# A change to a kernel

A Trainium2 kernel in Tile. Each change is traced through the code before it is run; then its result is given, and at the end why.

## The inputs

From the reference program:

~~~python
kernel_name = 'mk_cond_seq_d2_seqx_r2_ed7e4c'
~~~

The reference program's inputs, by name, type and shape:

~~~text
x: float32 [128, 128, 1024]
itok_B_1_2: int32 [128]
L0_cond_W_down: float32 [3, 1024, 512]
L0_cond_b_down: float32 [3, 512]
L0_cond_W_up: float32 [3, 512, 1024]
L0_cond_b_up: float32 [3, 1024]
L0_cond_gamma: float32 [3, 1024]
L0_cond_beta: float32 [3, 1024]
L1_cond_W_down: float32 [3, 1024, 512]
L1_cond_b_down: float32 [3, 512]
L1_cond_W_up: float32 [3, 512, 1024]
L1_cond_b_up: float32 [3, 1024]
L1_cond_ln_w: float32 [3, 1024]
L1_cond_ln_b: float32 [3, 1024]
~~~

## The kernel

This version passes the check below.

~~~python
import heapq
import itertools
from contextlib import ExitStack
import concourse.bass as bass
import concourse.tile as tile
from concourse import mybir
from concourse.bass import ds, ts
from concourse._compat import with_exitstack
F32 = mybir.dt.float32
I32 = mybir.dt.int32
AF = mybir.ActivationFunctionType
ALU = mybir.AluOpType
ENG = mybir.EngineType
AX = mybir.AxisListType
P = 128
SQ = 32
NQ = P // SQ
LN_EPS = 1e-05
@with_exitstack
def kernel_body(
    ctx: ExitStack,
    tc: tile.TileContext,
    x: bass.AP,
    itok: bass.AP,
    layers: list,
    out: bass.AP,
):
    nc = tc.nc
    B, S, H = x.shape
    R, _, K = layers[0][0].shape
    assert S == P and B == P and H == 2 * K and R == 3
    NPAIR = (B - R + 1) // 2
    W = H
    FIRST = ["B11", "B21", "T3", "B22", "T1", "T2", "T4"]
    ORDER = ["B11", "B21", "T2", "T1", "T3", "B22", "T4"]
    const = ctx.enter_context(tc.tile_pool(name="const", bufs=1))
    wpool = ctx.enter_context(tc.tile_pool(name="weights", bufs=1))
    work = ctx.enter_context(tc.tile_pool(name="work", bufs=2))
    small = ctx.enter_context(tc.tile_pool(name="small", bufs=3))
    psum = ctx.enter_context(tc.tile_pool(name="psum", bufs=2, space=bass.MemoryType.PSUM))
    dram = ctx.enter_context(tc.tile_pool(name="mid", bufs=1, space=bass.MemoryType.DRAM))
    NI = NPAIR + 1
    hd = [dram.tile([2, S, K], F32, tag=f"hd{n}", name=f"hd{n}") for n in range(NI)]
    mid = [dram.tile([2, S, H], F32, tag=f"mid{n}", name=f"mid{n}") for n in range(NI)]
    scratch = {
        (layer, up): {
            t: dram.tile([P, R, W], F32, tag=f"{t}_{layer}{up}", name=f"{t}_{layer}{up}")
            for t in ("T1", "T2", "T3", "T4")
        }
        for layer in range(2)
        for up in (0, 1)
    }
    def flat(tag, bufs, name, size=2048):
        return work.tile([P, size], F32, tag=tag, name=name, bufs=bufs)
    def block_rows(layer, up, name, q, r):
        w = layers[layer][2 if up else 0]
        rows, cols = w.shape[1] // NQ, w.shape[2] // 2
        k, n = int(name[1]) - 1, int(name[2]) - 1
        src = w[r, ds(q * rows + k * rows // 2, rows // 2), ts(n, cols)]
        return src.rearrange("(j i) c -> i j c", i=SQ)
    def load_block(dst, layer, up, name, roles):
        cols = layers[layer][2 if up else 0].shape[2] // 2
        for q in range(NQ):
            for k, r in enumerate(roles):
                nc.sync.dma_start(
                    dst[ts(q, SQ), k].rearrange("p (j c) -> p j c", c=cols),
                    block_rows(layer, up, name, q, r),
                )
    def weight_tile(name):
        return wpool.tile([P, R, W], F32, tag="w", name=name, bufs=8)
    def table(v, tag):
        t = wpool.tile([P, R, H], F32, tag=tag, name=tag)[:, :, 0 : v.shape[1]]
        nc.scalar.dma_start(t, v.rearrange("(o r) n -> o r n", o=1).to_broadcast((P, R, v.shape[1])))
        return t
    def bias_table(v, tag):
        n = v.shape[1] // 2
        t = table(v, tag)
        nc.vector.tensor_tensor(t[:, :, n:], t[:, :, n:], t[:, :, 0:n], ALU.subtract)
        return t
    def first_weights():
        t = {}
        for name in ("B11", "B21", "B12", "B22"):
            t[name] = weight_tile(name + "_00")
            load_block(t[name], 0, 0, name, range(R))
        return t
    def first_sums(t):
        for name in ("T1", "T2", "T4"):
            t[name] = weight_tile(name + "_00")
        for r in range(R):
            nc.vector.tensor_tensor(t["T1"][:, r], t["B12"][:, r], t["B11"][:, r], ALU.subtract)
            nc.vector.tensor_tensor(t["T2"][:, r], t["B22"][:, r], t["T1"][:, r], ALU.subtract)
        for r in range(R):
            nc.vector.tensor_tensor(t["B12"][:, r], t["B22"][:, r], t["B12"][:, r], ALU.subtract)
            nc.vector.tensor_tensor(t["T4"][:, r], t["B21"][:, r], t["T2"][:, r], ALU.subtract)
        t["T3"] = t.pop("B12")
    def load_later(layer, up, r):
        u = wpool.tile([P, 3, W], F32, tag="bu", name="sums_u")
        v = wpool.tile([P, 3, W], F32, tag="gamma", name="sums_v")
        for k, name in enumerate(("B11", "B12", "B22")):
            load_block(u[:, k : k + 1], layer, up, name, [r])
        load_block(v[:, 0:1], layer, up, "B21", [r])
        return u, v
    def later_sums(layer, up, r, u, v):
        nc.vector.tensor_tensor(v[:, 1], u[:, 1], u[:, 0], ALU.subtract)
        nc.vector.tensor_tensor(v[:, 2], u[:, 2], v[:, 1], ALU.subtract)
        nc.vector.tensor_tensor(u[:, 1], u[:, 2], u[:, 1], ALU.subtract)
        nc.vector.tensor_tensor(v[:, 0], v[:, 0], v[:, 2], ALU.subtract)
        for name, src in (("T1", v[:, 1]), ("T2", v[:, 2]), ("T3", u[:, 1]), ("T4", v[:, 0])):
            nc.sync.dma_start(scratch[layer, up][name][:, r], src)
    def load_weight(t, layer, up, name):
        t[name] = weight_tile(f"{name}_{layer}{up}")
        if name[0] == "B":
            load_block(t[name], layer, up, name, range(R))
        else:
            nc.sync.dma_start(t[name], scratch[layer, up][name])
    area = flat("s", 3, "sorting", 1792)
    used = [0]
    def f32(shape, name):
        n = 1
        for k in shape[1:]:
            n *= k
        piece = area[:, used[0] : used[0] + n]
        used[0] += n
        assert used[0] <= 1152
        if len(shape) == 3:
            piece = piece.rearrange("p (a b) -> p a b", b=shape[2])
        return piece
    def clamped(raw, shape, name):
        low = f32(shape, name)
        nc.vector.tensor_scalar(low, raw, float(-R), float(R - 1), ALU.max, ALU.min)
        wrap = f32(shape, name)
        nc.vector.tensor_scalar(wrap, low, 0.0, float(R), ALU.is_lt, ALU.mult)
        nc.vector.tensor_tensor(low, low, wrap, ALU.add)
        return low
    raw_row = const.tile([P, B], I32, name="raw_row")
    nc.sync.dma_start(raw_row, itok.rearrange("(o b) -> o b", o=1).to_broadcast((P, B)))
    raw_col = const.tile([P, 1], I32, name="raw_col")
    nc.sync.dma_start(raw_col, itok.rearrange("(b o) -> b o", o=1))
    weights = first_weights()
    iota_i = const.tile([P, B], I32, name="iota_i")
    nc.gpsimd.iota(iota_i, [[1, B]], base=0, channel_multiplier=0)
    iota_c = const.tile([P, 1], I32, name="iota_c")
    nc.gpsimd.iota(iota_c, [[0, 1]], base=0, channel_multiplier=1)
    iota_row, iota_col = f32([P, B], "iota_row"), f32([P, 1], "iota_col")
    nc.vector.tensor_copy(iota_row, iota_i)
    nc.vector.tensor_copy(iota_col, iota_c)
    mhalf = const.tile([P, 2], F32, name="mhalf")
    nc.vector.memset(mhalf, -0.5)
    eps = const.tile([P, 1], F32, name="eps")
    nc.vector.memset(eps, LN_EPS)
    role_row = clamped(raw_row, [P, B], "role_row")
    role_col = clamped(raw_col, [P, 1], "role_col")
    eq, lower = f32([P, B], "eq"), f32([P, B], "lower")
    nc.vector.tensor_scalar(eq, role_row, role_col, None, ALU.is_equal)
    nc.vector.tensor_scalar(lower, iota_row, iota_col, None, ALU.is_lt)
    nc.vector.tensor_tensor(lower, lower, eq, ALU.mult)
    rank = f32([P, 1], "rank")
    nc.vector.tensor_reduce(rank, lower, AX.X, ALU.add)
    count = f32([P, R], "count")
    hit = f32([P, B], "hit")
    for r in range(R):
        nc.vector.tensor_scalar(hit, role_row, float(r), None, ALU.is_equal)
        nc.vector.tensor_reduce(count[:, r : r + 1], hit, AX.X, ALU.add)
    count_i = const.tile([P, R], I32, name="count_i")
    nc.vector.tensor_copy(count_i, count)
    odd_i = const.tile([P, R], I32, name="odd_i")
    nc.vector.tensor_scalar(odd_i, count_i, 1, None, ALU.bitwise_and)
    odd, even = f32([P, R], "odd"), f32([P, R], "even")
    nc.vector.tensor_copy(odd, odd_i)
    nc.vector.tensor_tensor(even, count, odd, ALU.subtract)
    own = f32([P, 3], "own")
    nc.vector.memset(own, 0.0)
    pref = f32([P, R, 3], "pref")
    nc.vector.memset(pref, 0.0)
    sel = f32([P, R], "sel")
    for r in range(R):
        nc.vector.tensor_copy(pref[:, r, 0:1], even[:, r : r + 1])
        if r:
            nc.vector.tensor_tensor(
                pref[:, r, 1:2], pref[:, r - 1, 1:2], even[:, r - 1 : r], ALU.add
            )
            nc.vector.tensor_tensor(
                pref[:, r, 2:3], pref[:, r - 1, 2:3], odd[:, r - 1 : r], ALU.add
            )
        nc.vector.tensor_scalar(sel[:, r : r + 1], role_col, float(r), None, ALU.is_equal)
        nc.vector.scalar_tensor_tensor(
            own, pref[:, r], sel[:, r : r + 1], own, ALU.mult, ALU.add
        )
    slot, left, move = f32([P, 1], "slot"), f32([P, 1], "left"), f32([P, 1], "move")
    nc.vector.tensor_tensor(slot, own[:, 1:2], rank, ALU.add)
    nc.vector.tensor_tensor(left, rank, own[:, 0:1], ALU.is_ge)
    nc.vector.scalar_tensor_tensor(
        move, own[:, 2:3], float(B - R + 1), slot, ALU.add, ALU.subtract
    )
    nc.vector.scalar_tensor_tensor(slot, move, left, slot, ALU.mult, ALU.add)
    onehot = f32([P, B], "onehot")
    nc.vector.tensor_scalar(onehot, iota_row, slot, None, ALU.is_equal)
    def gathered(col, name):
        wide = f32([P, SQ], name + "_wide")
        nc.vector.tensor_copy(wide, col.to_broadcast((P, SQ)))
        ps = psum.tile([P, 512], F32, tag="a", name=name + "_ps", bufs=2)
        nc.tensor.matmul(ps[0:SQ, 0:B], wide, onehot, start=True, stop=True)
        t = const.tile([1, B], I32, name=name)
        nc.vector.tensor_copy(t, ps[0:1, 0:B])
        return t
    zero = area[:, 1152:1792]
    nc.gpsimd.memset(zero, 0.0)
    for t in ("b", "e"):
        for k in range(3):
            ps = psum.tile([P, 512], F32, tag=t, name=f"{t}_{k}", bufs=3)
            nc.tensor.matmul(ps, zero[:, 0:P], zero[:, P:640], start=True, stop=True)
    perm = gathered(iota_col, "perm")
    role = gathered(role_col, "role")
    def reg(t, s, engines, top):
        return nc.values_load(
            t[0:1, s : s + 1],
            engines=engines,
            min_val=0,
            max_val=top,
            skip_runtime_bounds_check_because="computed on the chip, always in this range",
        )
    def roles(n, engines):
        if n < NPAIR:
            r = reg(role, 2 * n, engines, R - 1)
            return [r, r]
        return [reg(role, 2 * n + s, engines, R - 1) for s in range(2)]
    def samples(n, engine):
        return [reg(perm, 2 * n + s, [engine], B - 1) for s in range(2)]
    def quartered(t, srcs):
        for s, src in enumerate(srcs):
            n = src.shape[-1] // NQ
            for q in range(NQ):
                nc.sync.dma_start(
                    t[s][ts(q, SQ)], src[:, ts(q, n)].rearrange("(a t) c -> t a c", t=SQ)
                )
    def x_of(layer, n, engine):
        if layer:
            return [mid[n][s] for s in range(2)]
        return [x[ds(i, 1)].rearrange("o s h -> (o s) h") for i in samples(n, engine)]
    def winograd_sums(dst, a):
        half = a.shape[2] // 2
        a11, a12, a21, a22 = (a[:, i, ts(k, half)] for i in range(2) for k in range(2))
        nc.gpsimd.tensor_tensor(dst[:, 1], a11, a21, ALU.subtract)
        nc.gpsimd.tensor_tensor(a21, a21, a22, ALU.add)
        nc.gpsimd.tensor_tensor(dst[:, 0], a21, a11, ALU.subtract)
        nc.gpsimd.tensor_tensor(dst[:, 2], a12, dst[:, 0], ALU.subtract)
    def product(ps, a, w, r, cols, start=False):
        n = a.shape[1]
        for j in range(n):
            nc.tensor.matmul(
                ps[:, 0:cols],
                a[:, j],
                w[:, ds(r, 1), ts(j, cols)],
                start=start and j == 0,
                stop=j == n - 1,
                skip_group_check=True,
            )
    BANKS = {"b": 3, "a": 2, "e": 3}
    def bank(t, tag):
        return psum.tile([P, 512], F32, tag=t, name=f"{t}{tag}", bufs=BANKS[t])
    def seeded(t, tag, bias, r, cols):
        ps = bank(t, tag)
        k = "be".index(t)
        nc.scalar.copy(ps[:, 0:cols], bias[:, ds(r, 1), ts(k, cols)].rearrange("p o n -> p (o n)"))
        return ps
    def item_products(item, cols):
        n, a, w, rr, sums = item.n, item.a, item.w, item.rr, item.sums
        half = a.shape[2] // 2
        A = lambda i, k: a[:, i, ts(k, half)]
        ps = {}
        seed = lambda t, key, r: ps.update({key: seeded(t, item.tag, item.bias, r, cols)})
        if n < NPAIR:
            r = rr[0]
            def s1():
                product(ps["b"], A(0, 0), w["B11"], r, cols)
                item.begin(0, 0, ps["b"])
            def s2():
                ps["a"] = bank("a", item.tag)
                product(ps["a"], A(0, 1), w["B21"], r, cols, True)
                item.end(0, 0, ps["a"])
            def s3():
                product(ps["b"], sums[:, 0], w["T2"], r, cols)
                item.begin(0, 1, ps["b"])
            def s4():
                product(ps["e"], A(1, 0), w["T1"], r, cols)
                item.begin(1, 1, ps["e"])
            def s5():
                product(ps["b"], sums[:, 1], w["T3"], r, cols)
                item.end(1, 1, ps["b"])
            def s6():
                product(ps["e"], sums[:, 2], w["B22"], r, cols)
                item.end(0, 1, ps["e"])
            def s7():
                product(ps["b"], A(1, 1), w["T4"], r, cols)
                item.whole(1, 0, ps["b"])
            steps = [(2 * i, f) for i, f in enumerate((s1, s2, s3, s4, s5, s6, s7))]
            return steps + [(-4, lambda: seed("b", "b", r)), (1.5, lambda: seed("e", "e", r))]
        def left_over(s):
            r = rr[s]
            def t1():
                product(ps[s, "b"], A(s, 0), w["B11"], r, cols)
                item.begin(s, 1, ps[s, "b"])
                product(ps[s, "b"], A(s, 1), w["B21"], r, cols)
                item.whole(s, 0, ps[s, "b"])
            def t2():
                product(ps[s, "e"], A(s, 0), w["T1"], r, cols)
                product(ps[s, "e"], A(s, 1), w["B22"], r, cols)
                item.end(s, 1, ps[s, "e"])
            return [
                (6 * s - 4, lambda: seed("b", (s, "b"), r)),
                (6 * s - 1, lambda: seed("e", (s, "e"), r)),
                (6 * s, t1),
                (6 * s + 3, t2),
            ]
        return left_over(0) + left_over(1)
    class Down:
        LOAD, REST, PREPARE = -11.9, -11.8, -8.8
        def __init__(self, layer, n, w, tables):
            self.layer, self.n, self.w, self.bias = layer, n, w, tables[0]
            self.tag = f"d{layer}_{n}"
        def load(self):
            self.xq = [
                flat("q", 4, f"xq{self.tag}_{s}", H).rearrange("p (a c) -> p a c", a=NQ)
                for s in range(2)
            ]
            quartered(self.xq, x_of(self.layer, self.n, ENG.SP))
        def load_rest(self):
            pass
        def prepare(self):
            self.a = flat("t", 3, "xT" + self.tag).rearrange("p (s j c) -> p s j c", s=2, c=P)
            for s in range(2):
                nc.vector.transpose(
                    self.a[:, s].rearrange("p j (a t) -> p j a t", t=SQ),
                    self.xq[s].rearrange("p a (j i) -> p j a i", i=SQ),
                )
            self.sums = None
            if self.n < NPAIR:
                self.sums = flat("s", 3, "S" + self.tag, 1792)[:, 0:1536].rearrange(
                    "p (m j c) -> p m j c", m=3, c=P
                )
                winograd_sums(self.sums, self.a)
            self.rr = roles(self.n, [ENG.PE, ENG.Activation])
        def products(self):
            return [(0 if self.n < NPAIR else -0.5, self.first)] + item_products(self, K // 2)
        def first(self):
            self.h = flat("h", 2, "h" + self.tag, K * 2).rearrange("p (s n) -> p s n", s=2)
        def part(self, s, k):
            return self.h[:, s, ts(k, K // 2)]
        def begin(self, s, k, ps):
            nc.scalar.copy(self.part(s, k), ps[:, 0 : K // 2])
        def end(self, s, k, ps):
            y = self.part(s, k)
            nc.vector.tensor_tensor(y, ps[:, 0 : K // 2], y, ALU.add)
            nc.scalar.activation(y, y, AF.Gelu)
        def whole(self, s, k, ps):
            nc.scalar.activation(self.part(s, k), ps[:, 0 : K // 2], AF.Gelu)
        def finish(self):
            at = 12.5
            return [(at, lambda: nc.scalar.dma_start(hd[self.n].rearrange("s p n -> p s n"), self.h))]
    class Up:
        LOAD, REST, PREPARE = -11.5, -7, -5.5
        def __init__(self, layer, n, w, tables):
            self.layer, self.n, self.w, self.tables = layer, n, w, tables
            self.bias = tables[0]
            self.tag = f"u{layer}_{n}"
        def load(self):
            self.hq = flat("q", 4, "hq" + self.tag, H).rearrange(
                "p (s a c) -> p s a c", s=2, a=NQ
            )
            quartered([self.hq[:, s] for s in range(2)], [hd[self.n][s] for s in range(2)])
        def load_rest(self):
            self.x = flat("t", 3, "x" + self.tag).rearrange("p (s n) -> p s n", s=2)
            for s, src in enumerate(x_of(self.layer, self.n, ENG.SP)):
                nc.sync.dma_start(self.x[:, s], src)
        def prepare(self):
            both = flat("s", 3, "hT" + self.tag, 1792)
            self.a = both[:, 0:1024].rearrange("p (s j c) -> p s j c", s=2, c=P)
            for s in range(2):
                nc.vector.transpose(
                    self.a[:, s].rearrange("p j (a t) -> p j a t", t=SQ),
                    self.hq[:, s].rearrange("p a (j i) -> p j a i", i=SQ),
                )
            self.sums = None
            if self.n < NPAIR:
                self.sums = both[:, 1024:1792].rearrange("p (m j c) -> p m j c", m=3, c=P)
                winograd_sums(self.sums, self.a)
            self.rr = roles(self.n, [ENG.PE, ENG.DVE, ENG.Pool, ENG.Activation])
            self.stat = small.tile([P, 2, 2], F32, tag="stat", name="stat" + self.tag)
        def products(self):
            return item_products(self, H // 2)
        def part(self, s, k):
            return self.x[:, s, ts(k, H // 2)]
        def begin(self, s, k, ps):
            y = self.part(s, k)
            nc.vector.tensor_tensor(y, ps, y, ALU.add)
        def end(self, s, k, ps):
            y = self.part(s, k)
            nc.vector.scalar_tensor_tensor(
                y, ps, 1.0, y, ALU.mult, ALU.add, accum_out=self.stat[:, s, k : k + 1]
            )
        whole = end
        def finish(self):
            steps = []
            for s in range(2):
                t = (10.4 if self.n < NPAIR else 6 * s + 3.4) if s == 0 else 12.4
                one = lambda n: small.tile([P, 2], F32, tag=n, name=n + self.tag, bufs=6)
                box = {}
                row = lambda k, s=s: self.tables[k][:, ds(self.rr[s], 1), :].rearrange(
                    "p o n -> p (o n)"
                )
                def squares(s=s, box=box, one=one):
                    part, box["m"], box["v"] = one("part"), one("mean"), one("var")
                    nc.scalar.mul(part, self.stat[:, s], -1.0 / H)
                    m, v = box["m"][:, 0:1], box["v"][:, 0:1]
                    nc.scalar.activation(m, part[:, 0:1], AF.Identity, bias=part[:, 1:2])
                    box["o"] = flat("q", 4, f"o{self.tag}_{s}", H)
                    nc.scalar.activation(box["o"], self.x[:, s], AF.Square, bias=m, accum_out=v)
                    nc.scalar.activation(v, v, AF.Identity, bias=eps, scale=1.0 / H)
                    nc.gpsimd.tensor_tensor(v, v, mhalf[:, 0:1], ALU.pow)
                def scaled(s=s, box=box, row=row):
                    nc.vector.scalar_tensor_tensor(
                        box["o"], self.x[:, s], box["m"][:, 0:1], row(1), ALU.add, ALU.mult
                    )
                def stored(s=s, box=box, row=row):
                    o, v = box["o"], box["v"][:, 0:1]
                    if s == 0:
                        nc.scalar.mul(o, o, v)
                        nc.gpsimd.tensor_tensor(o, o, row(2), ALU.add)
                    else:
                        nc.vector.scalar_tensor_tensor(o, o, v, row(2), ALU.mult, ALU.add)
                    if self.layer == 0:
                        dst = mid[self.n][s]
                    else:
                        i = reg(perm, 2 * self.n + s, [ENG.SP], B - 1)
                        dst = out[ds(i, 1)].rearrange("o s h -> (o s) h")
                    nc.sync.dma_start(dst, o)
                steps += [(t, squares), (t + 1.3, scaled), (t + 3.1, stored)]
            return steps
    SLOTS = 7
    events = []
    count_ = itertools.count()
    def at(time, step):
        heapq.heappush(events, (time, next(count_), step))
    bd = [bias_table(layers[0][1], "beta")]
    first_sums(weights)
    state = {(0, 0): (weights, bd)}
    later = [(layer, up, r) for layer, up in ((0, 1), (1, 0), (1, 1)) for r in range(R)]
    phases = [(0, 0), (0, 1), (1, 0), (1, 1)]
    def begin(ph):
        layer, up = ph
        v = layers[layer]
        if up:
            state[ph] = ({}, [bias_table(v[3], "bu"), table(v[4], "gamma")])
        else:
            state[ph] = ({}, [bias_table(v[1], "bu")])
    def move_bias(ph):
        state[ph] = (state[ph][0], [bias_table(layers[ph[0]][1], "beta")])
    def make(ph, n, box):
        layer, up = ph
        box["item"] = (Up if up else Down)(layer, n, *state[ph])
    sequence = list(range(NPAIR // 2)) + [NPAIR] + list(range(NPAIR // 2, NPAIR))
    for k, ph in enumerate(phases):
        for m, n in enumerate(sequence):
            base = SLOTS * (k * NI + m)
            box = {}
            kind = Up if ph[1] else Down
            at(base + kind.LOAD, lambda ph=ph, n=n, box=box: (make(ph, n, box), box["item"].load()))
            at(base + kind.REST, lambda box=box: box["item"].load_rest())
            def go(box=box, base=base):
                item = box["item"]
                item.prepare()
                for time, step in item.products() + item.finish():
                    at(base + time, step)
            at(base + kind.PREPARE, go)
            if ph == (1, 0) and m == NI // 2:
                at(base, lambda: move_bias((1, 0)))
        if k + 1 < len(phases):
            nxt = phases[k + 1]
            at(base - 2 * SLOTS, lambda nxt=nxt: begin(nxt))
            if nxt[1]:
                end = base + 2 * SLOTS - 1
                at(end, lambda nxt=nxt: state[nxt][1].append(table(layers[nxt[0]][5], "beta")))
            names = FIRST if k == 0 else ORDER
            for i, name in enumerate(ORDER):
                free = 2 * ORDER.index(names[i - 1]) if i else -SLOTS
                at(base + free + 0.75, lambda nxt=nxt, name=name: load_weight(state[nxt][0], *nxt, name))
    for i, job in enumerate(later):
        uv = []
        at(SLOTS * (4 + 2 * i) + 0.25, lambda job=job, uv=uv: uv.extend(load_later(*job)))
        at(SLOTS * (5 + 2 * i) + 0.25, lambda job=job, uv=uv: later_sums(*job, *uv))
    while events:
        heapq.heappop(events)[2]()
_INS = [
    "x", "itok_B_1_2",
    "L0_cond_W_down", "L0_cond_b_down", "L0_cond_W_up", "L0_cond_b_up", "L0_cond_gamma", "L0_cond_beta",
    "L1_cond_W_down", "L1_cond_b_down", "L1_cond_W_up", "L1_cond_b_up", "L1_cond_ln_w", "L1_cond_ln_b",
]
def kernel(**inputs):
    import numpy as _np
    import concourse.bacc as _bacc
    import concourse.tile as _tile
    from concourse import mybir as _mybir
    from concourse.bass_utils import run_bass_kernel_spmd as _run
    nc = _bacc.Bacc("TRN2", target_bir_lowering=False, num_devices=1)
    arrays, args = {}, []
    for name in _INS:
        a = _np.ascontiguousarray(inputs[name])
        arrays[f"in_{name}_dram"] = a
        args.append(nc.dram_tensor(f"in_{name}_dram", a.shape, _mybir.dt.from_np(a.dtype), kind="ExternalInput").ap())
    shape = inputs["x"].shape
    out = nc.dram_tensor("out_0_dram", shape, F32, kind="ExternalOutput").ap()
    with _tile.TileContext(nc) as tc:
        kernel_body(tc, args[0], args[1], [args[2:8], args[8:14]], out)
    r = _run(nc, [arrays], core_ids=[0])
    return r.results[0]["out_0_dram"]
~~~

## The check

Each version is built for the chip and then run in the instruction-level simulator with its race detector on. The run must end, and the outputs must be finite and agree with the reference within bounds. A version can fail by a data race, a semaphore race, a deadlock, NaN or inf, wrong values, a read of memory that it has not written, or a refusal by the build. The simulator fills memory that was never written with NaN and refuses most reads of bytes that still belong to an earlier tile. Tile gives a tile its slot at its first write; tiles of one tag take their slots in the order in which the code first writes them, while other ready work may be reordered; a deadlock over slots is found when the kernel is built. The race detector takes semaphore waits and drains, with what follows from them, as order. Queue order serves between TensorE's matmuls and transposes, except in the row-tile case below; on another engine it does not order a compute instruction's write after an earlier compute instruction's read, whatever the distance. It also counts as data races, when nothing orders them, two engines on one PSUM bank and 32-partition quadrant, reads included; two matmuls from different row tiles of one tiling mode into one bank and quadrant; and two Pool instructions in which different Q7 cores both read or both write the same 16 partitions, the cores being counted from each operand's start partition. A wait on an engine's compute instruction covers its earlier compute instructions. Most reads of SBUF or PSUM bytes last written under another tensor's name are refused, padding included.

## Change 1, to the kernel above

~~~diff
--- before.py
+++ after.py
@@ -12,6 +12,7 @@
 ALU = mybir.AluOpType
 ENG = mybir.EngineType
 AX = mybir.AxisListType
+IN_ORDER = mybir.DependencyInfo(mybir.DependencyClass.NoSync, mybir.DependencyReason.DATA)
 P = 128
 SQ = 32
 NQ = P // SQ
@@ -488,8 +489,18 @@
         uv = []
         at(SLOTS * (4 + 2 * i) + 0.25, lambda job=job, uv=uv: uv.extend(load_later(*job)))
         at(SLOTS * (5 + 2 * i) + 0.25, lambda job=job, uv=uv: later_sums(*job, *uv))
+    issued = {}
+    traced = nc.cur_bb.bb.instructions
     while events:
-        heapq.heappop(events)[2]()
+        step = heapq.heappop(events)[2]
+        before = len(traced)
+        step()
+        for i in traced[before:]:
+            if str(i.engine).split('.')[-1] not in "PE".split(): continue
+            last = issued.get(i.engine)
+            if last is not None:
+                tc.add_manual_dep(i, last.name, IN_ORDER, reason="order of the steps")
+            issued[i.engine] = i
 _INS = [
     "x", "itok_B_1_2",
     "L0_cond_W_down", "L0_cond_b_down", "L0_cond_W_up", "L0_cond_b_up", "L0_cond_gamma", "L0_cond_beta",
~~~

### Trace

1. The diff, hunk by hunk.
Hunk 1 adds the constant `IN_ORDER`, a `DependencyInfo` of class `NoSync` and reason `DATA`. It touches no buffer.
Hunk 2 rewrites the event loop. After each `step()`, every instruction traced in that step whose engine name matches "PE" gets `tc.add_manual_dep(i, last.name, IN_ORDER, ...)` to the previous such instruction. No tile, tag, shape or index changes. What it can affect is the TensorE issue order, and through it the PSUM tags "a" (2 slots), "b" (3) and "e" (3), and the tags "w" (8), "t" (3) and "s" (3) that matmuls read.

2. The filter. `"PE".split()` is the list `["PE"]`, so the test is an exact match on the last dotted part of the engine name. The kernel names TensorE as `ENG.PE`, so PE instructions pass and all others hit `continue`. `issued` starts empty, so the first PE instruction in the loop gets no edge. The six zero matmuls and the two in `gathered` come before the loop and stay outside the chain.

3. Is the call legal? The arguments are an instruction, another instruction's name, a `DependencyInfo` and `reason`, which is the form Tile gives for this call. Both ends are on one engine and the first argument is the later instruction. `traced = nc.cur_bb.bb.instructions` is taken once. The lines that decide whether it is a live list or a copy are not printed. With a copy, `traced[before:]` is empty and the kernel equals the passing one. With a live list the chain is built, and the steps below trace that case. The kernel has no `tc.If` or `For_i`, so the code opens no new block inside the loop.

4. What enters the chain? Two kinds of instruction: the matmuls of `product`, and the PE register loads from `roles(self.n, [ENG.PE, ...])` in `prepare`. Those loads read `role[0:1, s : s + 1]`, which `gathered` writes before the loop. Every new edge runs from a later traced instruction to an earlier one, and so does every read or write dependency. Edges alone therefore form no cycle. A cycle would need a slot whose release depends on something later in the chain.

5. The order of the chain. An item has `base = 7 * (k * 64 + m)`, since `NPAIR = (128 - 3 + 1) // 2 = 63` and `NI = 64`. Its steps s1 to s7 sit at base + 0, 2, ..., 12. Item m+1 runs at base + 7, 9, ..., 19, so the chain alternates: s4(m) at 6, s1(m+1) at 7, s5(m) at 8, s2(m+1) at 9, and so on. The role load of a Down item is traced at base − 8.8 and that of an Up item at base − 5.5, both ahead of the item's s1.

6. Slots of tag "b", 3 deep. Is a tile ever first written while three earlier ones still wait on later matmuls? For m = 0 the seed is at −4 and the last read, `item.whole(1, 0, ps["b"])`, is at 12. For m = 1 the span is 3 to 19, for m = 2 it is 10 to 26, and for m = 3 the seed is at 17, after m = 0 ended at 12. At most three are live. The left-over item sits at m = 31 with "b" tiles spanning −4 to 0 and 2 to 6. At its time 2, m = 29 ended at −2 and its own first tile at 0, leaving m = 30 (ends at 5). At 3, m = 32 seeds the third slot. At 10, m = 33 finds two free slots. The last item, m = 63 of phase (1, 1), has no successor.

7. Tags "e" and "a". An "e" tile spans 1.5 to 10 and the next 8.5 to 17, so two are live. The left-over item spans −1 to 3 and 5 to 9, beside m = 30 (ends at 3) and m = 32 (starts at 8.5), so two at most. An "a" tile is written and read inside s2, in `product(ps["a"], ...)` and `item.end(0, 0, ps["a"])`. Neither tag waits on a later matmul.

8. Tags "t" and "s". Down's `self.a` ("t") is written at −8.8 and last read by s7 at 12, a span of 20.8, under the 21 that three slots at period 7 allow. Up's `self.x` spans −7 to 13.7 (`scaled` at 12.4 + 1.3), which is 20.7. At the Down to Up change, with base at the first Up item, the write at −7 follows the Down tile that ended at −21 + 12 = −9. At the Up to Down change, the write at −8.8 needs the Up tile that ends at −21 + 13.7 = −7.3, so it is traced 1.5 too early. Does the chain close this into a cycle? The new tile's matmul readers start at 0. The release needs `squares` at −8.6 and `scaled` at −7.3, which depend on s7 at −9, earlier in the chain. The only PE instruction traced at −8.8 is the role load, and it does not read the tile. `scaled` is a VectorE instruction traced after the waiting transposes, but VectorE gets no new edge and may still run it first. For "s", Down spans −8.8 to 10 and Up −5.5 to 12. At the Up to Down change the needed tile ends at −9, before −8.8.

9. Tag "w", 8 slots. With base at the last item of a phase, B11 of the next phase loads at −6.25 into the spare slot. Each later load is at `free + 0.75`, just after the step that last reads the old weight: for `ORDER`, B21 at 0.75 after s1 at 0, T2 at 2.75, up to T4 at 10.75 after s6 at 10. For k = 0, `FIRST` gives 0.75, 2.75, 8.75, 10.75, 6.75 and 4.75. The readers of the next phase need B11 at 7, B21 at 9, T2 at 11, T1 at 13, T3 at 15, B22 at 17 and T4 at 19. Each load is traced before its reader and after the matmul that frees a slot, so chain order satisfies it.

10. Can the edges remove a wait? They are added on top of the tracked dependencies and carry no semaphore. The Trainium skill, "TensorE: Matmul & The Clock Gate", states that matmuls start and end in program order. All operands in the loop span 128 partitions from partition 0, so no row tiles share a bank.

11. Values. `seeded` writes the bias with ScalarE and `product` accumulates without `start`. The Trainium skill, "PSUM — Partial Sum Buffer", states that such a matmul adds only where the written-bit is set. The full-bank zero matmuls set the bits for the three "b" and three "e" slots. In the loop only "a" tiles use `start=True`, in their own banks. The order within one bank was already fixed by the shared tile, so the sums are unchanged.

12. Weighing. No fault was found on any path. The riskiest effect is the slot wait on tag "t" at the Up to Down change. It is closed because the filter line leaves VectorE free and the release needs only s7 at −9, which precedes the waiting item's matmuls in the chain. A refusal of the edge on a register load remains a small unknown. The forecast is a pass.

Verdict before the run: it passes the check (chance of passing: 84 in 100).

### Result

The version passed the check.

## Why change 1 passed

A near version deadlocked:

~~~text
DeadlockException: Deadlock detected!
Tile bu_10415 (needed by I-10416, InstDMACopy from kernel.py::74) is waiting for a slot of tag 'bu' (without tag= or offset=, a tile's tag is its name) of pool 'weights' (bufs=1); all of that tag's slots are held by bu_5097.
If the tiles on a line above must be live at the same time, raise bufs= for their tag or give some of them another tag.
  line 522, in kernel: with _tile.TileContext(nc) as tc:
~~~

From that version to this one:

~~~diff
--- before.py
+++ after.py
@@ -497,4 +497,5 @@
         step()
         for i in traced[before:]:
+            if str(i.engine).split('.')[-1] not in "PE".split(): continue
             last = issued.get(i.engine)
             if last is not None:
~~~

The weak point is tag "bu", which has one slot (`bufs=1` in the message). `at(base - 2 * SLOTS, lambda nxt=nxt: begin(nxt))` traces the next table's `nc.scalar.dma_start` in `table` at base − 14, base being the phase's last item. At the change from (0, 1) to (1, 0), the old "bu" table is still read by five later `nc.scalar.copy` calls in `seeded`, at base − 12.5, −11, −5.5, −4 and +1.5. The message names bu_10415 waiting on bu_5097, needed by the DMA at line 74, which is the one in `table`. These are those two tables. The "bu" tiles before the (0, 1) table are named `sums_u`, and `move_bias` ends the reads of the (1, 0) table in mid-phase, long before the (1, 1) table is loaded.

The rule comes from the code and the message: a slot is freed only after its tile's last use, here the last of those copies. The near version chains every engine, so those copies must follow a DMA on their own engine that needs their slot. The build finds the cycle and gives no program.

The same lines stand in the passing kernel, where ScalarE is unchained and the DMA can be placed after the last copy. The line `if str(i.engine).split('.')[-1] not in "PE".split(): continue` keeps that freedom. The matmul chain agrees with it: the new table's first seed is at base + 3 and its matmuls at base + 7, after the last old read at base + 1.5.

On a chip. No chip run of this version is shown, and a pass in the simulator leaves that open.

The trace in hindsight. Steps 2 and 4 decided it: only TensorE is chained, and only a slot wait can close a cycle. The trace never examined tag "bu", where the near version deadlocked: step 1 leaves it out, and step 12 ranks tag "t" as riskiest. The filter line credited there for VectorE also frees ScalarE, which is what "bu" needs. Step 3 rested on left-out lines; the deadlock shows that `traced[before:]` yields instructions, so the edit is not inert. The build raised no refusal, which settles step 12's doubt about register loads. Whether "t" alone deadlocks with VectorE chained is not run.

To carry over. When a change pins an engine's instructions to trace order, list every tag, single-slot tables included, whose new tile is first written before the old tile's last read is traced. Check that the chain does not put that last reader, or anything it depends on, behind the waiting write.
